# A change to a kernel

A Trainium2 kernel in raw Bass. Each change is traced through the code before it is run; then its result is given, and at the end why.

## The inputs

From the reference program:

~~~python
kernel_name = 'mk_adaln_d2_jaxref_r8_e98f23'
~~~

The reference program's inputs, by name, type and shape:

~~~text
L0_attn_x: float32 [8, 256, 128]
L0_attn_w_q: float32 [128, 1024]
L0_attn_w_kv: float32 [128, 1024]
L0_attn_w_proj: float32 [64, 1]
L0_attn_ln_local_g: float32 [64]
L0_attn_ln_local_b: float32 [64]
L0_attn_ln_global_g: float32 [64]
L0_attn_ln_global_b: float32 [64]
L0_attn_w_out: float32 [1024, 128]
L0_attn_b_out: float32 [128]
L0_ffn_gate_w: float32 [4, 128, 2730]
L0_ffn_gate_b: float32 [4, 2730]
L0_ffn_up_w: float32 [4, 128, 2730]
L0_ffn_up_b: float32 [4, 2730]
L0_ffn_down_w: float32 [4, 2730, 128]
L0_ffn_down_b: float32 [4, 128]
L0_ffn_router_w: float32 [128, 4]
L0_c: float32 [8, 128]
L0_wmod: float32 [128, 768]
L1_attn_Wq: float32 [128, 128]
L1_attn_bq: float32 [128]
L1_attn_Wk: float32 [128, 128]
L1_attn_bk: float32 [128]
L1_attn_Wv: float32 [128, 128]
L1_attn_bv: float32 [128]
L1_attn_Wo: float32 [128, 128]
L1_attn_bo: float32 [128]
L1_attn_rel_bias: float32 [32, 16]
L1_attn_W1: float32 [128, 128]
L1_attn_b1: float32 [128]
L1_attn_W2: float32 [128, 128]
L1_attn_b2: float32 [128]
L1_ffn_Wg: float32 [128, 16]
L1_ffn_w1: float32 [16, 128, 512]
L1_ffn_w2: float32 [16, 512, 128]
L1_c: float32 [8, 128]
L1_wmod: float32 [128, 768]
~~~

## The kernel

This version passes the check below. Parts that the changes do not touch are left out, as marked.

~~~python
from contextlib import ExitStack
import concourse.bass as bass
from concourse import mybir
import numpy as np
F32 = mybir.dt.float32
F32R = mybir.dt.float32r
BF16 = mybir.dt.bfloat16
U32 = mybir.dt.uint32
I32 = mybir.dt.int32
ALU = mybir.AluOpType
ACT = mybir.ActivationFunctionType
X = mybir.AxisListType.X
P = 128
NB, NT, D = 8, 256, 128
TILES = NT // P
TOK = NB * NT
H0, DH0 = 16, 64
HP = H0 // 2
INNER = H0 * DH0
# ... lines 20 to 41 left out
for _name, _width in (("ident", P), ("ones", P), ("before", P), ("mask", MCOLS), ("cosk", TILES * DH0),
                      ("sink", TILES * DH0), ("rotq", 2 * NT), ("segs", TILES * 32), ("iota", SEG),
# ... lines 44 to 47 left out
def constants():
# ... lines 49 to 61 left out
    freq = (1.0 / np.float32(10000.0) ** (np.arange(0, DH0, 2, dtype=np.float32) / np.float32(DH0))).astype(np.float32)
    angle = (np.arange(NT, dtype=np.float32)[:, None] * freq[None, :]).astype(np.float32)
    angle = np.concatenate([angle, angle], 1)
    sign = np.where(np.arange(DH0) < DH0 // 2, -1.0, 1.0)
    cos, sin = np.cos(angle.astype(np.float64)), np.sin(angle.astype(np.float64)) * sign
    put("cosk", cos.reshape(TILES, P, DH0).transpose(1, 0, 2))
    put("sink", sin.reshape(TILES, P, DH0).transpose(1, 0, 2))
    scale = float(DH0) ** -0.5
    both = np.stack([np.tile(cos.T, (2, 1)), np.tile(sin.T, (2, 1))], 1) * scale
# ... lines 71 to 80 left out
class Bank:
# ... lines 82 to 84 left out
    def index(self, name, slot):
        early = [x for x, kind in self.order if kind == "E"]
        late = [x for x, kind in self.order if kind == "L"]
        every = [x for x, _ in self.order]
        ne, nl = len(early), len(late)
        if isinstance(slot, int) and slot <= 0:
            return (slot + 1) * ne + early.index(name)
# ... lines 92 to 120 left out
def known_zero(n):
    return isinstance(n, int) and n <= 0
def layer0_attention(nc, io, keep):
    with ExitStack() as ctx:
        def sb(name, shape, dt=F32):
            return ctx.enter_context(nc.sbuf_tensor(name, shape, dt))
        def sem(name):
            return ctx.enter_context(nc.semaphore(name))
# ... lines 129 to 135 left out
        half = sb("half", [P, TILES * H0])
        wq = sb("wq", [P, 2, INNER])
        wkv = sb("wkv", [P, INNER])
        wout = sb("wout", [P, HP, D])
        wproj = sb("wproj", [P, DH0])
        lng = sb("lng", [P, 4, DH0])
# ... lines 142 to 159 left out
        kvc = sb("kvc", [P, TILES, INNER])
        V = sb("V", [P, 2, TILES, INNER])
        wmod = V[:].rearrange("p a t c -> p (a t c)")[:, 0:12 * D].rearrange("p (l n) -> p l n", l=2)
        modr = kvc[0:NB].rearrange("p t c -> p (t c)")[:, 0:12 * D].rearrange("p (l n) -> p l n", l=2)
        mean = sb("mean", [P, TILES, H0])
        ssq = sb("ssq", [P, TILES, H0])
        krs = sb("krs", [P, TILES, H0])
        lg = sb("lg", [P, TILES, H0])
        seg = sb("seg", [H0, 4, NT])
        segm = sb("segm", [H0, 3, NSEG])
        pk = sb("pk", [P, TILES, H0])
        wk = sb("wk", [P, TILES, INNER])
        gc = sb("gc", [P, 4, DH0])
        gsq = sb("gsq", [P, 4, DH0])
        gst = sb("gst", [P, 3, 4])
        gk = sb("gk", [P, 4, DH0])
        gv = sb("gv", [32, 2, HP, P])
        kT = sb("kT", [P, 2, HP, KW])
# ... lines 178 to 184 left out
        attT = sb("attT", [P, HP, NT])
# ... lines 186 to 190 left out
        h2 = sb("h2", [P, TILES, D])
        h2T = sb("h2T", [P, NT])
        rl = sb("rl", [P, TILES, 8])
        top = sb("top", [P, TILES, 8])
        topi = sb("topi", [P, TILES, 8], U32)
        topf = sb("topf", [P, TILES, 2])
        hot = sb("hot", [P, 2, TILES, E0])
        both = sb("both", [P, TILES, E0])
        seen = sb("seen", [P, TILES + 1, E0])
        pos = sb("pos", [P, TILES, E0])
        hp_ = sb("hotpos", [P, 2, TILES, E0])
        slotf = sb("slotf", [P, 2, TILES])
        ew = sb("ew", [P, 3, TILES])
        tilesf = sb("tilesf", [P, 2 * E0 + 1])
        tilesi = sb("tilesi", [P, E0], I32)
        slot_now = sb("slot_now", [P, 2, TILES], U32)
        slots, mixw = keep["slots"], keep["mixw"]
        S = ctx.enter_context(nc.psum_tensor("S", [P, 2, 512], F32))
        PT = ctx.enter_context(nc.psum_tensor("PT", [P, 2, 512], F32))
        Q = ctx.enter_context(nc.psum_tensor("Q", [P, 512], F32))
        O = ctx.enter_context(nc.psum_tensor("O", [P, 512], F32))
        A0 = ctx.enter_context(nc.psum_tensor("A0", [P, 512], F32))
        A1 = ctx.enter_context(nc.psum_tensor("A1", [P, 512], F32))
        const_in = sem("const_in"); w_in = sem("w_in"); small_in = sem("small_in")
        cast = sem("cast"); half_set = sem("half_set"); gv_zero = sem("gv_zero");
        pt_zero = sem("pt_zero"); seen_zero = sem("seen_zero"); rl_set = sem("rl_set"); zero_set = sem("zero_set")
        silu_c = sem("silu_c"); mod_mm = sem("mod_mm"); mod_step = sem("mod_step"); mod_out = sem("mod_out")
        rel_in = sem("rel_in"); rel_mm = sem("rel_mm"); rel_out = sem("rel_out"); rel_d = sem("rel_d")
        filled = sem("filled"); taken = sem("taken")
        x_in = sem("x_in"); modb_in = (sem("modb_in0"), sem("modb_in1")); wq_in = sem("wq_in")
        ln_step = sem("ln_step")
        ln_rstd = sem("ln_rstd")
        kv_rot = sem("kv_rot")
        kv_a = sem("kv_a"); kv_r = sem("kv_r"); kv_mean = sem("kv_mean"); kv_c = sem("kv_c")
        kv_sq = sem("kv_sq"); kv_ss = sem("kv_ss"); kv_norm = sem("kv_norm")
        lg_mul = sem("lg_mul"); lg_red = sem("lg_red"); seg_step = sem("seg_step"); seg_exp = sem("seg_exp")
        wk_done = sem("wk_done")
        g_step = sem("g_step"); g_sq = sem("g_sq"); g_norm = sem("g_norm")
        gv_in = sem("gv_in")
        q_mm = sem("q_mm"); q_rot = sem("q_rot"); q_sum = sem("q_sum")
        s_mm = sem("s_mm"); s_max = sem("s_max"); s_exp = sem("s_exp")
        pT_mm = sem("pT_mm"); pT_out = sem("pT_out")
        z_recip = sem("z_recip"); p_norm = sem("p_norm"); o_mm = sem("o_mm"); aT_out = sem("aT_out")
        r_step = sem("r_step"); ln2_rstd = sem("ln2_rstd"); h2_done = sem("h2_done")
        t_step = sem("t_step"); t_exp = sem("t_exp"); slot_out = sem("slot_out"); kv_rstd = sem("kv_rstd"); g_rstd = sem("g_rstd")
        scat = sem("scat"); count_mm = sem("count_mm"); count_out = sem("count_out")
        bank0 = Bank(sem("a0_full"), sem("a0_drained"), "kv00:E kv10:E out:L lgT:E h2T:L G:E kT2:E gkT:E pos:L")
        bank1 = Bank(sem("a1_full"), sem("a1_drained"), "hT:E kv01:E kv11:E pkT:E router:L kT0:E kT1:E kT3:E")
        where = {}
        for b, t in ((bank0, A0), (bank1, A1)):
            for name, _ in b.order:
                where[name] = (b, t)
        n_w, n_wq, n_small = 5, 4, 2
        block = ctx.enter_context(nc.Block())
        @block.sync
        def _(sp):
            sp.dma_start(cT[:], io["cT"]).then_inc(small_in, 16)
            sp.dma_start(wmod, io["wmod"].rearrange("l p n -> p l n")).then_inc(small_in, 16)
            sp.dma_start(relb[:], io["rel_bias"]).then_inc(rel_in, 16)
            sp.dma_start(bucket[:], io["bucket"]).then_inc(rel_in, 16)
            sp.dma_start(const[:], io["const"]).then_inc(const_in, 16)
            sp.dma_start(xt[:], io["x"].rearrange("(n p) d -> p n d", p=P)).then_inc(x_in, 16)
            sp.wait_ge(mod_step, 7)
            sp.dma_start(mod_d.rearrange("l b n -> b l n"), modr).then_inc(mod_out, 16)
            sp.dma_start(wkv[:], io["w_kv"]).then_inc(w_in, 16)
            sp.dma_start(wproj[:], io["w_proj"].partition_broadcast(P)).then_inc(w_in, 16)
            sp.dma_start(lng[:], io["ln"].partition_broadcast(P)).then_inc(w_in, 16)
            sp.dma_start(bout[:], io["b_out"].partition_broadcast(P)).then_inc(w_in, 16)
            sp.dma_start(rw[:], io["router_w"]).then_inc(w_in, 16)
# ... lines 260 to 262 left out
            w_halves = io["w_q"].rearrange("p (h s d) -> p h s d", s=2, d=DH0 // 2)
            q_halves = wq[:, 1].rearrange("p (h s d) -> p h s d", s=2, d=DH0 // 2)
# ... lines 265 to 272 left out
            for e in range(E0):
                sp.dma_start(io["list0"][e * TOK:(e + 1) * TOK].rearrange("(p a r) d -> p a (r d)", p=P, r=2), zero[:, None, :].broadcast_to([P, TOK // P // 2, 256])).then_inc(filled, 16)
            sp.dma_start(io["list1"][0:TOK].rearrange("(p a r) d -> p a (r d)", p=P, r=2), zero[:, None, :].broadcast_to([P, TOK // P // 2, 256])).then_inc(filled, 16)
            sp.wait_ge(gv_zero, 1)
            def pooled_values(b, bp):
                sp.wait_ge(g_norm, 3 * (b + 1))
                if not known_zero(b - 1):
                    sp.wait_ge(o_mm, HP * (b - 1))
                take_waits(sp, taken)
                for g in range(4):
                    for e in range(2):
                        sp.dma_start(gv[16 * e:16 * e + 16, bp, 2 * g:2 * g + 2, e * DH0:(e + 1) * DH0],
# ... lines 285 to 294 left out
        def _(pe):
# ... lines 296 to 319 left out
                if t == 0 and n == 0:
                    bank1.wait_emptied(pe, "hT", slot)
                bank, a = use(f"kv{t}{n}", slot)
                pe.matmul(a[:], hT[:, bp, t * P:(t + 1) * P], wkv[:, n * 512:(n + 1) * 512],
                          start=True, stop=True).then_inc(bank.full, 1)
            def lgT_mm(slot, b):
                pe.wait_ge(lg_red, 2 * (b + 1))
                bank, a = use("lgT", slot)
                for k in range(TILES):
                    mm = pe.transpose(a[0:H0, k * P:(k + 1) * P], lg[:, k, :], ident)
                mm.then_inc(bank.full, 1)
            def pkT_mm(slot, b):
                pe.wait_ge(seg_step, SEG_STEPS * (b + 1))
                bank, a = use("pkT", slot)
                take_waits(pe, taken)
                for k in range(TILES):
                    mm = pe.transpose(a[:, k * H0:(k + 1) * H0], seg[:, 2, k * P:(k + 1) * P], ident[0:H0, 0:H0])
                mm.then_inc(bank.full, 1)
            def G_mm(slot, b):
                pe.wait_ge(wk_done, 2 * (b + 1))
                bank, a = use("G", slot)
                for g in range(4):
                    for k in range(TILES):
                        mm = pe.matmul(a[32 * g:32 * g + 32, 0:256], cst("segs")[:, 32 * k:32 * k + 32],
                                       wk[:, k, 256 * g:256 * g + 256], start=(k == 0), stop=(k == TILES - 1))
                mm.then_inc(bank.full, 1)
            def gkT_mm(slot, b):
                pe.wait_ge(g_norm, 3 * (b + 1))
                bank, a = use("gkT", slot)
                for u in range(2):
                    mm = pe.transpose(a[:, u * P:(u + 1) * P], gk[:, 2 * u:2 * u + 2, :], ident)
                mm.then_inc(bank.full, 1)
            def kT_mm(slot, b, bp, c):
                if c == 0:
                    pe.wait_ge(kv_norm, 6 * (b + 1))
                bank, a = use(f"kT{c}", slot)
                for u in range(2):
                    for k in range(TILES):
                        mm = pe.transpose(a[:, u * NT + k * P:u * NT + (k + 1) * P],
                                          V[:, bp, k, (2 * c + u) * P:(2 * c + u + 1) * P], ident)
                mm.then_inc(bank.full, 1)
            def q_proj(n, bp, hp):
                if not known_zero(n):
                    pe.wait_ge(q_rot, n)
                for s in range(2):
                    mm = pe.matmul(Q[:, s * NT:(s + 1) * NT], wq[:, s, hp * P:(hp + 1) * P], hT[:, bp, :],
                                   start=True, stop=True)
                mm.then_inc(q_mm, 1)
            def scores(n, b, bp, hp):
                if hp == 0:
                    bank1.wait_emptied(pe, "kT3", b - 1)
                    bank0.wait_emptied(pe, "gkT", b - 1)
                pe.wait_ge(q_sum, n + 1)
                if not known_zero(n):
                    pe.wait_ge(s_exp, 4 * n)
                for e, at in ((0, 0), (1, SCOLS - P)):
                    pe.matmul(S[:, e, M_AT[e]:SCOLS], identb[:], maskb[:, at:at + SCOLS - M_AT[e]], start=True, stop=False,
                              skip_group_check=True)
                for t, e, to, lo, w in ((1, 0, 0, NSEG, KEYS[1]), (1, 1, 0, 0, KEYS[1]), (0, 0, 0, NSEG, P), (0, 1, 0, 0, KEYS[0]),
                                        (0, 0, P, 0, NSEG)):
                    head = slice(e * DH0, (e + 1) * DH0)
                    mm = pe.matmul(S[:, e, S_AT[t] + to:S_AT[t] + to + w], qr[head, hp % 2, t * P:(t + 1) * P],
                                   kT[head, bp, hp, lo:lo + w], start=False, stop=(t == 0), skip_group_check=True)
                mm.then_inc(s_mm, 1)
            def pT_tr(n, hp):
                pb = hp % 2
                pe.wait_ge(p_norm, n + 1)
                if not known_zero(n):
                    pe.wait_ge(pT_out, n)
# ... lines 389 to 395 left out
            def av(n, b, bp, hp):
# ... lines 397 to 403 left out
                for kt, first, keys in ((0, 0, 0), (1, P, 2 * P)):
                    for e in range(2):
                        head = (2 * hp + e) * DH0
                        mm = pe.matmul(O[e * DH0:(e + 1) * DH0, first:NT], V[:, bp, kt, head:head + DH0],
                                       pT[:, pb, e, keys:keys + NT - first], start=False, stop=(kt == 1), skip_group_check=True)
                mm.then_inc(o_mm, 1)
            def out_mm(slot, b):
                pe.wait_ge(aT_out, 8 * (b + 1))
                bank, a = use("out", slot)
                for t in range(TILES):
                    for hp in range(HP):
                        mm = pe.matmul(a[:, t * P:(t + 1) * P], attT[:, hp, t * P:(t + 1) * P], wout[:, hp, :],
                                       start=(hp == 0), stop=(hp == HP - 1))
# ... lines 417 to 436 left out
            def slot_program(slot, bp):
                heads, early, late, _ = parts(slot)
                np_ = 1 - bp
                for hp in range(HP):
                    n = slot * HP + hp
                    if hp == 0 and early:
# ... lines 443 to 446 left out
                    if isinstance(slot, int) and slot == -1 and hp == HP - 1:
# ... lines 448 to 450 left out
                    if hp < HP - 1 and heads:
                        q_proj(n + 1, bp, hp + 1)
                    if hp == HP - 1 and early:
                        q_proj(n + 1, np_, 0)
# ... lines 455 to 458 left out
                    if early and hp == 7:
                        for c in (2, 3):
                            kT_mm(slot, slot + 1, np_, c)
                    if (late if hp < 2 else heads):
                        av(n - 2, slot if hp > 1 else slot - 1, bp if hp > 1 else np_, (hp - 2) % HP)
                    if last:
                        pT_tr(n - 1, (hp - 1) % HP)
                    if early and hp in (0, 1):
                        for k in range(2):
                            kv_mm(slot, slot + 1, np_, hp, k)
                    if early and hp == 4:
# ... lines 470 to 472 left out
                    if early and hp == 5:
                        pkT_mm(slot, slot + 1)
                    if early and hp == 6:
                        kT_mm(slot, slot + 1, np_, 0)
                        G_mm(slot, slot + 1)
                        kT_mm(slot, slot + 1, np_, 1)
                    if early and hp == 7:
                        gkT_mm(slot, slot + 1)
                    if late and hp == 7:
                        pos_mm(slot, slot - 1)
            over_slots(pe, slot_program)
            pe.wait_ge(t_step, T_STEPS * NB)
            pe.wait_ge(q_rot, NB * HP)
            pe.matmul(Q[:, 0:E0], cst("ones"), seen[:, TILES, :], start=True, stop=True).then_inc(count_mm, 1)
        @block.scalar
        def _(act):
            act.wait_ge(small_in, 16 * n_small)
            act.activation(sT[:], cT[:], ACT.Silu).then_inc(silu_c, 1)
            act.wait_ge(rel_mm, 1)
            act.copy(relt[:], Q[0:H1, :]).then_inc(rel_out, 1)
            def exponentials(n, hp):
                act.wait_ge(s_max, n + 1)
                for t in (1, 0):
                    for e in range(2):
                        act.activation(prob[:, hp % 2, prob_at(t, e):prob_at(t, e) + KEYS[t]],
                                       S[:, e, S_AT[t]:S_AT[t] + KEYS[t]], ACT.Exp,
                                       bias=negmax[:, hp % 2, t, e:e + 1],
                                       accum_out=Z[:, hp % 2, t, e:e + 1]).then_inc(s_exp, 1)
            def normalise(n, pb):
                act.wait_ge(z_recip, n + 1)
                for t in (1, 0):
                    for e in range(2):
# ... lines 505 to 510 stand in the diff
                b, l = slot + 1, slot - 1
                for hp in range(HP):
                    n = slot * HP + hp
                    if early and hp == 0:
                        bank1.wait_full(act, "hT", slot)
                        if not known_zero(b - 1):
                            act.wait_ge(q_mm, HP * (b - 1))
                        act.copy(hT[:, np_, :], A1[:, 0:NT]).then_inc(bank1.drained, 1)
                    last = heads if hp > 0 else late
                    if last:
                        normalise(n - 1, (hp - 1) % 2)
                    if heads:
                        if not (isinstance(n, int) and n < 2):
                            act.wait_ge(pT_mm, n - 1)
                        exponentials(n, hp)
                    if (late if hp < 2 else heads):
                        m = n - 2
                        act.wait_ge(o_mm, m + 1)
                        if late and hp == 2:
                            bank0.wait_full(act, "out", slot)
                        act.copy(attT[:, (hp - 2) % HP, :], O[:, 0:NT]).then_inc(aT_out, 1)
                    if last:
                        m, pb = n - 1, (hp - 1) % 2
                        act.wait_ge(pT_mm, m + 1)
                        if not (isinstance(m, int) and m < 2):
                            act.wait_ge(o_mm, m - 1)
                        act.copy(pT[:, pb, 0, :], PT[:, 0, :])
                        act.copy(pT[:, pb, 1, :], PT[:, 1, :]).then_inc(pT_out, 1)
                    if early and hp in (0, 1):
                        t = hp
                        for k, (bank, a) in enumerate(((bank0, A0), (bank1, A1))):
                            bank.wait_full(act, f"kv{t}{k}", slot)
                            if k == 0 and not known_zero(b):
                                act.wait_ge(kv_r, 2 * b + t - 1)
                            act.copy(kvraw[:, t, k * 512:(k + 1) * 512], a[:]).then_inc(bank.drained, 1)
                    if early and hp in (2, 3):
# ... lines 547 to 552 stand in the diff
                    if late and hp == 4:
                        bank0.wait_full(act, "h2T", slot)
                        if not known_zero(l):
                            bank1_router_read = T_STEPS * (l - 1) + 1
                            act.wait_ge(t_step, bank1_router_read)
                        act.copy(h2T[:], A0[:, 0:NT]).then_inc(bank0.drained, 1)
                    if early and hp == 6:
                        bank0.wait_emptied(act, "G", slot)
                        act.activation(gsq[:], gc[:], ACT.Square).then_inc(g_sq, 1)
                    if late and hp == 7:
                        act.wait_ge(t_step, T_STEPS * l + 4)
                        act.activation(ew[:, 1, :], ew[:, 0, :], ACT.Exp).then_inc(t_exp, 1)
                    if early and hp in (6, 7):
                        for c in ((0, 1) if hp == 6 else (2, 3)):
                            bank, a = where[f"kT{c}"]
                            bank.wait_full(act, f"kT{c}", slot)
                            if c == 0 and not known_zero(b - 1):
                                act.wait_ge(s_mm, HP * (b - 1))
                            act.copy(kT[:, np_, 2 * c:2 * c + 2, NSEG:KEYS[1]],
                                     a[:].rearrange("p (u k) -> p u k", u=2)).then_inc(bank.drained, 1)
            over_slots(act, slot_program)
        @block.vector
        def _(dve):
            dve.memset(PT[:], 0.0).then_inc(pt_zero, 1)
            dve.memset(gv[:], 0.0).then_inc(gv_zero, 1)
            dve.memset(slots[:, NB * TILES:, :], 0)
            dve.memset(seen[:], 0.0).then_inc(seen_zero, 1)
            dve.memset(rl[:], -3.0e38).then_inc(rl_set, 1)
            dve.memset(half[:], -0.5).then_inc(half_set, 1)
            dve.memset(zero[:], 0.0).then_inc(zero_set, 1)
            dve.wait_ge(mod_mm, 1)
            for l in range(2):
# ... lines 585 to 606 left out
            def mods(b, m):
                return modb[:, bass.ds(b, 1), m * D:(m + 1) * D].broadcast_to([P, TILES, D])
# ... lines 609 to 618 left out
                for t in range(TILES):
                    i = dve.bn_aggr(mv[:, t, :], bn[:, t, :])
                i.then_inc(ln_step, 1)
                dve.wait_ge(ln_step, 6 * b + 2)
                dve.tensor_scalar(rs[:], mv[:, :, 1], EPS, None, ALU.add).then_inc(ln_step, 1)
            def layernorm1_end(b):
                dve.wait_ge(ln_rstd, b + 1)
                if not known_zero(b):
                    bank1.wait_emptied(dve, "hT", b - 2)
                xr = rows(xt, b)
                for t in range(TILES):
                    i = dve.tensor_scalar(h[:, t, :], xr[:, t, :], mv[:, t, 0:1], rs[:, t:t + 1], ALU.subtract, ALU.mult)
                i.then_inc(ln_step, 1)
                dve.wait_ge(ln_step, 6 * b + 4)
                dve.tensor_tensor(h[:], h[:], mods(b, MCA), ALU.mult).then_inc(ln_step, 1)
                dve.wait_ge(ln_step, 6 * b + 5)
                dve.tensor_tensor(h[:], h[:], mods(b, MSA), ALU.add).then_inc(ln_step, 1)
            def heads_of(a):
                return a.rearrange("p (h d) -> p h d", d=DH0)
            def kv_rotate(slot, b, t):
                bank0.wait_emptied(dve, f"kv{t}0", slot)
                bank1.wait_emptied(dve, f"kv{t}1", slot)
                if not known_zero(b):
                    dve.wait_ge(wk_done, 2 * b)
                dve.tensor_tensor(heads_of(kvr[:, t, :]), heads_of(kvraw[:, t, :]),
                                  cst("cosk")[:, None, t * DH0:(t + 1) * DH0].broadcast_to([P, H0, DH0]),
                                  ALU.mult).then_inc(kv_a, 1)
                dve.wait_ge(kv_a, 2 * b + t + 1)
                dve.wait_ge(kv_rot, 4 * b + 2 * t + 2)
                dve.tensor_tensor(kvr[:, t, :], kvr[:, t, :], kvs[:, t, :], ALU.add).then_inc(kv_r, 1)
                dve.wait_ge(kv_r, 2 * b + t + 1)
                dve.tensor_reduce(mean[:, t, :], heads_of(kvr[:, t, :]), X, ALU.add).then_inc(kv_mean, 1)
            def kv_center(b, t):
                dve.wait_ge(kv_mean, 2 * b + t + 1)
                if not known_zero(b):
                    dve.wait_ge(kv_norm, 6 * b)
                dve.scalar_tensor_tensor(out=heads_of(kvc[:, t, :]), in0=mean[:, t, :, None].broadcast_to([P, H0, DH0]),
                                         scalar=-1.0 / DH0, in1=heads_of(kvr[:, t, :]), op0=ALU.mult,
                                         op1=ALU.add).then_inc(kv_c, 1)
            def kv_variance(b):
                if not known_zero(b):
                    dve.wait_ge(kv_ss, 3 * b)
                for t in range(TILES):
                    dve.wait_ge(kv_sq, 2 * b + t + 1)
                    dve.tensor_reduce(ssq[:, t, :], heads_of(kvs[:, t, :]), X, ALU.add).then_inc(kv_ss, 1)
                dve.wait_ge(kv_ss, 3 * b + 2)
                dve.tensor_scalar(krs[:], ssq[:], 1.0 / DH0, EPS, ALU.mult, ALU.add).then_inc(kv_ss, 1)
            def logits(b):
                for t in range(TILES):
                    dve.wait_ge(lg_mul, 2 * b + t + 1)
                    dve.tensor_reduce(lg[:, t, :], heads_of(wk[:, t, :]), X, ALU.add).then_inc(lg_red, 1)
            def segment_softmax(slot, b):
                bank0.wait_full(dve, "lgT", slot)
                bank1.wait_emptied(dve, "pkT", slot - 1)
                by_seg = lambda a: a.rearrange("h (g s) -> h g s", s=SEG)
                dve.tensor_reduce(segm[:, 0, :], by_seg(A0[0:H0, 0:NT]), X, ALU.max).then_inc(seg_step, 1)
                dve.wait_ge(seg_step, SEG_STEPS * b + 1)
                dve.tensor_tensor(by_seg(seg[:, 0, :]), by_seg(A0[0:H0, 0:NT]),
                                  segm[:, 0, :, None].broadcast_to([H0, NSEG, SEG]),
                                  ALU.subtract).then_inc(bank0.drained, 1)
            def segment_weights(b):
                by_seg = lambda a: a.rearrange("h (g s) -> h g s", s=SEG)
                dve.wait_ge(seg_exp, b + 1)
                dve.tensor_reduce(segm[:, 1, :], by_seg(seg[:, 1, :]), X, ALU.add).then_inc(seg_step, 1)
                dve.wait_ge(seg_step, SEG_STEPS * b + 2)
                dve.reciprocal(segm[:, 2, :], segm[:, 1, :]).then_inc(seg_step, 1)
                dve.wait_ge(seg_step, SEG_STEPS * b + 3)
                dve.tensor_tensor(by_seg(seg[:, 2, :]), by_seg(seg[:, 1, :]),
                                  segm[:, 2, :, None].broadcast_to([H0, NSEG, SEG]), ALU.mult).then_inc(seg_step, 1)
            def weights_back(slot, b):
                bank1.wait_full(dve, "pkT", slot)
                if not known_zero(b):
                    dve.wait_ge(wk_done, 2 * b)
                dve.tensor_copy(pk[:], A1[:, 0:TILES * H0].rearrange("p (t h) -> p t h", t=TILES))\
                    .then_inc(bank1.drained, 1)
            def first_row_share(slot, bp):
                bank1.wait_emptied(dve, "pkT", slot)
                for t in range(TILES):
                    dve.tensor_tensor(heads_of(wk[:, t, :]), heads_of(kvr[:, t, :]),
                                      pk[:, t, :, None].broadcast_to([P, H0, DH0]), ALU.mult).then_inc(wk_done, 1)
                dve.wait_ge(kv_norm, 4)
                for t in range(TILES):
                    dve.tensor_tensor(heads_of(V[:, bp, t, :]), heads_of(V[:, bp, t, :]),
                                      lng[:, 1, None, :].broadcast_to([P, H0, DH0]), ALU.add).then_inc(kv_norm, 1)
            def pooled_norm(slot, b):
                bank0.wait_full(dve, "G", slot)
                if not known_zero(b):
                    dve.wait_ge(g_norm, 3 * b)
                G4 = heads_of(A0[:, 0:256])
                dve.tensor_reduce(gst[:, 0, :], G4, X, ALU.add).then_inc(g_step, 1)
                dve.wait_ge(g_step, G_STEPS * b + 1)
                dve.scalar_tensor_tensor(out=gc[:], in0=gst[:, 0, :, None].broadcast_to([P, 4, DH0]), scalar=-1.0 / DH0,
                                         in1=G4, op0=ALU.mult, op1=ALU.add).then_inc(bank0.drained, 1)
                dve.wait_ge(g_sq, b + 1)
                dve.tensor_reduce(gst[:, 1, :], gsq[:], X, ALU.add).then_inc(g_step, 1)
                dve.wait_ge(g_step, G_STEPS * b + 2)
                dve.tensor_scalar(gst[:, 2, :], gst[:, 1, :], 1.0 / DH0, EPS, ALU.mult, ALU.add).then_inc(g_step, 1)
            def pooled_keys(slot, b, bp):
                bank0.wait_full(dve, "gkT", slot)
                if not known_zero(b - 1):
                    dve.wait_ge(s_mm, HP * (b - 1))
                for at in (0, KEYS[1]):
                    for u in range(2):
                        i = dve.tensor_copy(kT[:, bp].rearrange("p (g u) k -> p g u k", u=2)[:, :, u, at:at + NSEG],
                                            A0[:, u * P:(u + 1) * P].rearrange("p (g s) -> p g s", g=4)[:, :, 0:NSEG])
                i.then_inc(bank0.drained, 1)
            def residual(slot, b):
                bank0.wait_full(dve, "out", slot)
                if not known_zero(b):
                    dve.wait_ge(r_step, R_STEPS * b)
                dve.tensor_tensor(res[:], A0[:, 0:NT].rearrange("p (t d) -> p t d", t=TILES),
                                  bout[:, None, :].broadcast_to([P, TILES, D]), ALU.add).then_inc(bank0.drained, 1)
                bank0.wait_emptied(dve, "out", slot)
                dve.tensor_tensor(res[:], res[:], mods(b, MGA), ALU.mult).then_inc(r_step, 1)
                dve.wait_ge(r_step, R_STEPS * b + 1)
                dve.tensor_tensor(rows(x1, b), rows(xt, b), res[:], ALU.add).then_inc(r_step, 1)
# ... lines 735 to 768 left out
            def choose(slot, b):
# ... lines 770 to 786 left out
                for k in range(2):
                    i = dve.tensor_tensor(hot[:, k], cst("iota")[:, None, 0:E0].broadcast_to([P, TILES, E0]),
                                          topf[:, :, k:k + 1].broadcast_to([P, TILES, E0]), ALU.is_equal)
# ... lines 790 to 797 left out
            def list_places(slot, b):
                T = T_STEPS * b
                bank0.wait_full(dve, "pos", slot)
                dve.scalar_tensor_tensor(out=pos[:], in0=cst("iota")[:, None, 0:E0].broadcast_to([P, TILES, E0]),
# ... lines 802 to 820 left out
            def slot_program(slot, bp):
                heads, early, late, norm = parts(slot)
                np_ = 1 - bp
                b, l = slot + 1, slot - 1
                for hp in range(HP):
                    n = slot * HP + hp
                    last = heads if hp > 0 else late
                    m, pb = n - 1, (hp - 1) % 2
                    if early and hp == 5:
# ... lines 830 to 840 left out
                    if (heads if hp < HP - 1 else early):
                        rotate_queries(n + 1, (hp + 1) % 2)
                    if early and hp in (1, 2):
# ... lines 844 to 847 left out
                    if early and hp == 3:
# ... lines 849 to 852 left out
                    if early and hp == 4:
# ... lines 854 to 856 left out
                    if early and hp == 5:
                        weights_back(slot, b)
                    if early and hp == 5 and known_zero(b):
                        first_row_share(slot, np_)
# ... lines 861 to 866 left out
                    if early and hp == 6:
# ... lines 868 to 870 left out
                    if early and hp == 7:
                        pooled_keys(slot, b, np_)
# ... lines 873 to 900 left out
                dve.wait_ge(count_out, 3 + e)
                dve.tensor_tensor(tilesf[:, E0 + e + 1:E0 + e + 2], tilesf[:, E0 + e:E0 + e + 1], tilesf[:, e:e + 1],
                                  ALU.add).then_inc(count_out, 1)
            dve.wait_ge(count_out, 3 + E0)
            dve.tensor_copy(keep["ntiles"][:], tilesf[:]).then_inc(count_out, 1)
        @block.gpsimd
        def _(pool):
            pool.wait_ge(w_in, 16 * n_w)
            pool.wait_ge(const_in, 16)
            pool.wait_ge(half_set, 1)
            def heads_of(a):
                return a.rearrange("p (h d) -> p h d", d=DH0)
            def per_head(a):
                return a[:, None, :].broadcast_to([P, H0, DH0])
            def swap_rotate(slot, b, t):
                bank0.wait_emptied(pool, f"kv{t}0", slot)
                bank1.wait_emptied(pool, f"kv{t}1", slot)
                if not known_zero(b):
                    pool.wait_ge(kv_ss, 3 * b)
                to = kvs[:, t, :].rearrange("p (h s d) -> p h s d", s=2, d=DH0 // 2)
                of = kvraw[:, t, :].rearrange("p (h s d) -> p h s d", s=2, d=DH0 // 2)
                for s in range(2):
                    at = t * DH0 + s * 32
                    pool.tensor_tensor(to[:, :, s, :], of[:, :, 1 - s, :],
                                       cst("sink")[:, None, at:at + 32].broadcast_to([P, H0, 32]), ALU.mult).then_inc(kv_rot, 1)
            def logit_products(b, t):
                pool.wait_ge(kv_r, 2 * b + t + 1)
                if not known_zero(b):
                    pool.wait_ge(g_step, G_STEPS * b)
                pool.tensor_tensor(heads_of(wk[:, t, :]), heads_of(kvr[:, t, :]), per_head(wproj[:]), ALU.mult).then_inc(lg_mul, 1)
            def normalise(b, bp):
                pool.wait_ge(kv_ss, 3 * (b + 1))
# ... lines 933 to 944 stand in the diff
                                       ALU.mult).then_inc(kv_norm, 1)
                if not known_zero(b):
                    for t in range(TILES):
                        pool.wait_ge(kv_norm, 6 * b + 3 + t)
                        pool.tensor_tensor(heads_of(V[:, bp, t, :]), heads_of(V[:, bp, t, :]), per_head(lng[:, 1, :]),
                                           ALU.add).then_inc(kv_norm, 1)
            def weigh(slot, b):
                bank1.wait_emptied(pool, "pkT", slot)
                for t in range(TILES):
                    pool.wait_ge(lg_red, 2 * b + t + 1)
                    pool.tensor_tensor(heads_of(wk[:, t, :]), heads_of(kvr[:, t, :]),
                                       pk[:, t, :, None].broadcast_to([P, H0, DH0]), ALU.mult).then_inc(wk_done, 1)
            def normalise_pooled(slot, b):
                pool.wait_ge(g_step, G_STEPS * (b + 1))
                pool.tensor_tensor(gst[:, 2, :], gst[:, 2, :], half[:, 0:4], ALU.pow).then_inc(g_rstd, 1)
                pool.wait_ge(g_rstd, b + 1)
                if not known_zero(b):
                    pool.wait_ge(gv_in, 128 * b)
                    bank0.wait_emptied(pool, "gkT", slot - 1)
                pool.tensor_tensor(gk[:], gc[:], gst[:, 2, :, None].broadcast_to([P, 4, DH0]), ALU.mult).then_inc(g_norm, 1)
                for k, op in ((2, ALU.mult), (3, ALU.add)):
                    pool.wait_ge(g_norm, 3 * b + k - 1)
                    pool.tensor_tensor(gk[:], gk[:], lng[:, k, None, :].broadcast_to([P, 4, DH0]), op).then_inc(g_norm, 1)
            def slot_program(slot, bp):
                heads, early, late, norm = parts(slot)
                np_ = 1 - bp
                b, l = slot + 1, slot - 1
                for hp in range(HP):
                    n = slot * HP + hp
                    if early and hp in (1, 2):
                        swap_rotate(slot, b, hp - 1)
                        logit_products(b, hp - 1)
                    if late and hp == 2:
                        pool.wait_ge(r_step, R_STEPS * l + 5)
                        pool.tensor_tensor(rs2[:], rs2[:], half[:, 0:TILES], ALU.pow).then_inc(ln2_rstd, 1)
                    if early and hp == 3:
                        normalise(b, np_)
                    if norm and hp == 4:
                        pool.wait_ge(ln_step, 6 * (slot + 2) + 3)
                        pool.tensor_tensor(rs[:], rs[:], half[:, 0:TILES], ALU.pow).then_inc(ln_rstd, 1)
                    if early and hp == 5 and not known_zero(b):
                        weigh(slot, b)
                    if early and hp == 6:
# ... lines 988 to 1009 left out
def layer0_experts(nc, io, keep):
    LAG, BUFS = 3, 4
    with ExitStack() as ctx:
# ... lines 1013 to 1016 left out
        def sem(name):
            return ctx.enter_context(nc.semaphore(name))
# ... lines 1019 to 1083 left out
        def _(pe):
# ... lines 1085 to 1101 left out
            def down(n, d):
                w, b = slice(d * P, (d + 1) * P), d % BUFS
# ... lines 1104 to 1108 left out
            def tile(e, t, n, first):
                pe.wait_ge(x_lo, n + 1)
                for c in range(CH0):
# ... lines 1112 to 1114 left out
                    w = slice(c * P, (c + 1) * P)
# ... lines 1116 to 1134 left out
        def _(act):
# ... lines 1136 to 1150 left out
            def split_high(e, n, c):
                if c < CH0 and c % 2 == 0:
                    wait_weights(act, n, e, c)
                    w = slice(c * P, (c + 1) * P)
# ... lines 1155 to 1197 left out
        def _(dve):
            dve.wait_ge(bias_in, 32)
            def split_weights(e, n, c):
                if c >= CH0:
                    return
                w = slice(c * P, (c + 1) * P)
# ... lines 1204 to 1274 left out
def layer1_attention(nc, io, keep):
    with ExitStack() as ctx:
# ... lines 1277 to 1280 left out
        def sem(name):
            return ctx.enter_context(nc.semaphore(name))
# ... lines 1283 to 1308 left out
        V = sb("V_1", [P, 2, 2, D])
# ... lines 1310 to 1349 left out
        pT_mm = sem("pT_mm"); recip = sem("recip"); p_done = sem("p_done"); pT_out = sem("pT_out"); B_mm = sem("B_mm"); B_out = sem("B_out"); o_mm = sem("o_mm")
# ... lines 1351 to 1403 left out
        def _(pe):
# ... lines 1405 to 1433 left out
            def av(n, slot, b, bp, u):
# ... lines 1435 to 1440 left out
                for e in range(2):
                    hh = 2 * pair + e
                    to = qb * D + hh * DH1
                    for kb in range(2):
                        mm = pe.matmul(O[bp][:, to:to + DH1], pT[:, u % 2, (2 * e + kb) * P:(2 * e + kb + 1) * P],
                                       V[:, bp, kb, hh * DH1:(hh + 1) * DH1], start=(kb == 0), stop=(kb == 1), skip_group_check=True)
                mm.then_inc(o_mm, 1)
# ... lines 1448 to 1517 left out
        def _(act):
# ... lines 1519 to 1521 left out
            def slot_program(slot, bp):
                heads, E, A, Bp = phases(slot)
                np_ = 1 - bp
                b, l, m = slot + 1, slot - 1, slot - 2
                for u in range(UNITS):
# ... lines 1527 to 1536 left out
                    if (heads if u >= 2 else A):
                        act.wait_ge(pT_mm, n - 1)
                        if not (isinstance(n, int) and n < 4):
                            act.wait_ge(o_mm, n - 3)
# ... lines 1541 to 1581 left out
                    if E and u == 11:
# ... lines 1583 to 1585 left out
                        act.copy(qn[:, np_, :].rearrange("p (r c) -> p r c", c=16), by_position(qkvs[:, Q_, :])).then_inc(reord, 1)
# ... lines 1587 to 1589 left out
                    if E and u == 13:
                        bankE.wait_full(act, "vT", slot)
                        if not known_zero(b - 1):
                            act.wait_ge(o_mm, UNITS * (b - 1))
                        act.copy(V[:, np_].rearrange("p k f -> p (k f)"), TE[:, 0:NT]).then_inc(bankE.drained, 1)
            over_rows(act, slot_program)
        @block.gpsimd
        def _(pool):
# ... lines 1598 to 1608 left out
            def slot_program(slot, bp):
                heads, E, A, Bp = phases(slot)
                np_ = 1 - bp
# ... lines 1612 to 1614 left out
                for u in range(UNITS):
# ... lines 1616 to 1635 left out
                    if E and u in (11, 12, 14, 15):
# ... lines 1637 to 1643 left out
                        for e in range(4):
                            hh = 4 * g + e
                            op = pool.tensor_tensor(kpad[:, np_, hh, :].rearrange("p (r c) -> p r c", c=16),
                                                    qkvs[:, K_, :].rearrange("p (c r) -> p r c", r=16),
                                                    cst("headmask")[:, hh:hh + 1, None].broadcast_to([P, 16, 16]), ALU.mult)
# ... lines 1649 to 1653 left out
        def _(dve):
# ... lines 1655 to 1657 left out
            def mods(b, m):
                return modb[:, bass.ds(b, 1), m * D:(m + 1) * D].broadcast_to([P, TILES, D])
# ... lines 1660 to 1680 left out
            def step_e(slot, b, k):
# ... lines 1682 to 1692 left out
                if k == 1:
                    weights = keep["mixw"][:, bass.ds(b * TILES, TILES), :]
                    op = dve.tensor_tensor(ya[:], ya[:], weights[:, :, :, None].broadcast_to([P, TILES, 2, D]), ALU.mult)
                elif k == 2:
                    op = dve.tensor_tensor(mixed[:], ya[:, :, 0, :], ya[:, :, 1, :], ALU.add)
                elif k == 3:
                    op = dve.tensor_tensor(mixed[:], mixed[:], modg[:, bass.ds(b, 1), :].broadcast_to([P, TILES, D]), ALU.mult)
# ... lines 1700 to 1713 left out
                elif k == 11:
                    op = dve.tensor_tensor(rows(hk, b), h[:], b2[:, 0:1, :].broadcast_to([P, TILES, D]), ALU.add)
                op.then_inc(dE, 1)
            def step_a(slot, l, lp, k):
                if k == 1:
                    dve.wait_ge(o_mm, UNITS * (l + 1))
# ... lines 1720 to 1746 left out
                elif k == 6:
                    op = dve.tensor_tensor(ab[:], a[:], b2[:, 1:2, :].broadcast_to([P, TILES, D]), ALU.add)
# ... lines 1749 to 1755 left out
            iota = cst("iota")[:, None, :].broadcast_to([P, TILES, E1])
            LOC, VALID, NEAR, BACK, AWAY = range(5)
            def step_b(slot, m, k):
# ... lines 1759 to 1799 left out
                elif k == 11:
                    op = dve.tensor_tensor(lm[:], rl[:], top[:, :, 0:1].broadcast_to([P, TILES, E1]), ALU.subtract)
                elif k == 12:
                    op = dve.tensor_tensor(hot[:], iota, topf[:, :, None].broadcast_to([P, TILES, E1]), ALU.is_equal)
# ... lines 1804 to 1899 left out
def layer1_experts(nc, io, keep):
    CH = HID1 // P
    with ExitStack() as ctx:
# ... lines 1903 to 1906 left out
        def sem(name):
            return ctx.enter_context(nc.semaphore(name))
# ... lines 1909 to 2001 left out
        def _(dve):
# ... lines 2003 to 2011 left out
            dve.tensor_tensor(gate[:].rearrange("p (b t) d -> p b t d", t=TILES), modg[:, :, None, :].broadcast_to([P, NB, TILES, D]),
                              factor[:, :, :, None].broadcast_to([P, NB, TILES, D]), ALU.mult).then_inc(gated, 1)
            dve.wait_ge(gated, 1)
            for k in range(PARTS):
                part = slice(k * PART, (k + 1) * PART)
# ... lines 2017 to 2036 left out
def layout(nc, inputs):
    a = {k: np.ascontiguousarray(v) for k, v in inputs.items()}
    laid = {
# ... lines 2040 to 2044 left out
        "w_proj": a["L0_attn_w_proj"].reshape(DH0),
# ... lines 2046 to 2098 left out
~~~

## The check

Each version is built for the chip and then run in the instruction-level simulator with its race detector on. The run must end, and the outputs must be finite and agree with the reference within bounds. A version can fail by a data race, a semaphore race, a deadlock, NaN or inf, wrong values, a read of memory that it has not written, or a refusal by the build. The simulator fills memory that was never written with NaN and refuses most reads of bytes that still belong to an earlier tile. The race detector takes semaphore waits and drains, with what follows from them, as order. Queue order serves between TensorE's matmuls and transposes, except in the row-tile case below; on another engine it does not order a compute instruction's write after an earlier compute instruction's read, whatever the distance. It also counts as data races, when nothing orders them, two engines on one PSUM bank and 32-partition quadrant, reads included; two matmuls from different row tiles of one tiling mode into one bank and quadrant; and two Pool instructions in which different Q7 cores both read or both write the same 16 partitions, the cores being counted from each operand's start partition. A wait on an engine's compute instruction covers its earlier compute instructions. Most reads of SBUF or PSUM bytes last written under another tensor's name are refused, padding included.

## Change 1, to the kernel above

~~~diff
--- before.py
+++ after.py
@@ -505,6 +505,14 @@
                         part = prob[:, pb, prob_at(t, e):prob_at(t, e) + KEYS[t]]
                         i = act.activation(part, part, ACT.Copy, scale=rZ[:, pb, t, e:e + 1])
                 i.then_inc(p_norm, 1)
+            def scale_values(b, bp, t):
+                act.wait_ge(kv_rstd, b + 1)
+                if not known_zero(b - 1):
+                    act.wait_ge(o_mm, HP * (b - 1))
+                for h in range(H0):
+                    head = slice(h * DH0, (h + 1) * DH0)
+                    i = act.activation(V[:, bp, t, head], kvc[:, t, head], ACT.Copy, scale=krs[:, t, h:h + 1])
+                i.then_inc(kv_norm, 1)
             def slot_program(slot, bp):
                 heads, early, late, _ = parts(slot)
                 np_ = 1 - bp
@@ -547,6 +555,8 @@
                         t = hp - 2
                         act.wait_ge(kv_c, 2 * b + t + 1)
                         act.activation(kvs[:, t, :], kvc[:, t, :], ACT.Square).then_inc(kv_sq, 1)
+                    if early and hp in (3, 4):
+                        scale_values(b, np_, hp - 3)
                     if early and hp == 4:
                         bank0.wait_emptied(act, "lgT", slot)
                         act.activation(seg[:, 1, :], seg[:, 0, :], ACT.Exp).then_inc(seg_exp, 1)
@@ -933,12 +943,6 @@
                 pool.tensor_tensor(krs[:].rearrange("p t h -> p (t h)"), krs[:].rearrange("p t h -> p (t h)"),
                                    half[:],
                                    ALU.pow).then_inc(kv_rstd, 1)
-                pool.wait_ge(kv_rstd, b + 1)
-                if not known_zero(b - 1):
-                    pool.wait_ge(o_mm, HP * (b - 1))
-                for t in range(TILES):
-                    pool.tensor_tensor(heads_of(V[:, bp, t, :]), heads_of(kvc[:, t, :]),
-                                       krs[:, t, :, None].broadcast_to([P, H0, DH0]), ALU.mult).then_inc(kv_norm, 1)
                 for t in range(TILES):
                     pool.wait_ge(kv_norm, 6 * b + 1 + t)
                     pool.tensor_tensor(heads_of(V[:, bp, t, :]), heads_of(V[:, bp, t, :]), per_head(lng[:, 0, :]),
~~~

### Trace

**Step 1. The diff, hunk by hunk.**
- Hunk 1 adds `scale_values(b, bp, t)` on ScalarE. It waits on `kv_rstd` and `o_mm`, runs 16 ACTIVATE copies of `kvc[:, t, head]` into `V[:, bp, t, head]` with scale `krs[:, t, h:h+1]`, and has one `kv_norm` increment, on the last.
- Hunk 2 calls it at `hp in (3, 4)` with t = 0 and 1, after the Square and before the segment exponential.
- Hunk 3 removes from Pool's `normalise` the waits `kv_rstd, b + 1` and `o_mm, HP * (b - 1)`, and the two multiplies `kvc * krs` into `V` with one `kv_norm` increment each.

**Step 2. Operands of the new instruction.** Each ACTIVATE reads a [128, 64] fp32 slice of `kvc` in SBUF, writes a [128, 64] fp32 slice of `V` in SBUF, and takes a [128, 1] `krs` column as scale. The Trainium skill (ScalarE: Activation LUTs) allows per-partition pointer operands for scale. H0 * DH0 = 16 * 64 = 1024, so one t is covered fully. Legal.

**Step 3. Does ScalarE get `krs` in its final state?** DVE writes `krs` in `kv_variance`, whose third `kv_ss` increment gives 3(b+1). Pool waits `kv_ss, 3 * (b + 1)`, raises it to the power and increments `kv_rstd`. ScalarE waits `kv_rstd, b + 1`. For b = 0 that is 1, for b = 7 it is 8. The chain also covers `kvc`: DVE wrote it before the Squares that feed `kv_sq`, and `kv_variance` waits for those. Closed by `act.wait_ge(kv_rstd, b + 1)`.

**Step 4. Can that wait deadlock?** Pool needs `kv_ss` 3(b+1), which needs `kv_sq` 2b+2. The second Square is issued at hp 3, just above `scale_values` in the ScalarE program. So for b = 0 both Squares, at hp 2 and hp 3, are queued before the new wait. Nothing in that chain needs ScalarE's later work in the printed lines. Some DVE lines at hp 3 are left out, so their extra waits cannot be checked. No cycle is visible.

**Step 5. Overwriting old data.** `V[:, bp]` held batch b-2. Its last reader is `av`, counted by `o_mm`; ScalarE waits `HP * (b - 1)`, for b = 2 that is 8, batch 0's heads. For b = 0 the bytes may hold `wmod`, read by the modulation matmuls. DVE waits `mod_mm, 1` before its later work, and `kv_rstd` follows from that work, so the order is inherited. For `krs` and `kvc` of the next batch, DVE's `kv_center` waits `kv_norm, 6 * b`; reaching 6b needs all six increments of earlier batches, ScalarE's two included, and `kv_variance` comes after it. Closed.

**Step 6. Who now increments `kv_norm`?** Before the change, for b = 0, Pool did 1 and 2 by scaling, then 3 and 4 by the gain multiply, with DVE adding 5 and 6. Now the four are:
- ScalarE scale t = 0
- ScalarE scale t = 1
- Pool gain t = 0
- Pool gain t = 1

The total per batch is still 6, so the end waits `6 * (b + 1)` in `kT_mm` and `kv_norm, 4` in `first_row_share` still need every increment before them. The intermediate waits are another matter.

**Step 7. The intermediate waits at b = 0.** Pool runs `pool.wait_ge(kv_norm, 6 * b + 1 + t)`.
- t = 0: wait for 1. Only ScalarE's t = 0 can be first, because ScalarE's increments are in order and Pool's own come after this wait. The wait is sound.
- Pool then multiplies `V[:, bp, 0, :]` by `lng` and its `.then_inc(kv_norm, 1)` raises the count.
- t = 1: wait for 2. Two increments can supply the second count: ScalarE's scale of t = 1, or Pool's own gain multiply of t = 0.

Does anything order ScalarE's t = 1 increment before Pool's t = 0 increment? Pool's only link to ScalarE is the wait for 1. ScalarE's t = 1 group waits `kv_rstd, 1`, already passed, and for b = 0 has no `o_mm` wait. Nothing makes either side hold for the other. The wait for 2 is ambiguous.

**Step 8. Which one arrives first in practice?** In slot -1, with no heads running, ScalarE goes from the t = 0 group to the t = 1 group at once. Sixteen ACTIVATEs of 64 elements with a pointer scale cost about 186 + 93 + 53 = 332 ns each, less about 93 ns overlap, near 3.8 µs in all. Pool's [128, 1024] two-input multiply at about 2.6 cycles per element at 1.2 GHz is near 2.2 µs. Pool's own increment probably comes first, the count is 2, and the wait for 2 passes while ScalarE is still writing `V[:, bp, 1, :]`. Pool then reads and rewrites those bytes, a data race as well.

**Step 9. A middle and a last trip.** For b = 3 the waits are 19 and 20. With heads active, ScalarE's t = 1 group sits in hp 4 behind normalise, exponentials, the `attT` copy and the `pT` copies, so the gap is larger. Pool's t = 0 multiply gives 20 and opens the wait. For b = 7 the values are 43 and 44, the same. The later waits `6 * b + 3 + t` are also weakened: 6b+3 can be met by Pool gain 0, Pool gain 1 and scale 0, with scale 1 still missing.

**Step 10. Correction to a possible escape.** "A wait on an engine's compute instruction covers its earlier compute instructions" does not help, since the wait for 2 has to cover a later ScalarE instruction. Pool program order does not help either: it orders only Pool's own increments.

**Step 11. Removed Pool waits.** `kv_rstd` and `o_mm` are inherited through the ScalarE increment for t = 0. For t = 1 the missing scale wait matters, but ScalarE's t = 0 group already made the `o_mm` wait. No separate fault arises.

**Step 12. Ranking.** The root fault is the shared count on `kv_norm`: already at b = 0, Pool's wait for 2 can be met by its own increment or by ScalarE's, on every schedule. The unordered access to `V[:, bp, 1, :]` follows after that wait passes. The ambiguous wait is met first, so a semaphore race is the forecast, with a data race on `V` as the near alternative.

Verdict before the run: it fails with a semaphore race (chance of passing: 3 in 100).

### Result

The version failed with a semaphore race.

~~~text
SemaphoreRace: Pool (I-5709) waits for semaphore $133 kv_norm >= 2, which can be met by Pool (I-5707) (incremented it to 2) and also by Activation (I-2380) (incremented it to 3): on hardware the wait may pass after either.
~~~

## Trying a fix

Step 7 found it: Pool's `kv_norm >= 2` at b = 0, t = 1 is met by Pool's own t = 0 gain (I-5707, to 2) or ScalarE's t = 1 scale (I-2380, to 3). Pool must count both scales before its first gain.

~~~diff
--- before.py
+++ after.py
@@ -944,6 +944,6 @@
                                    half[:],
                                    ALU.pow).then_inc(kv_rstd, 1)
-                for t in range(TILES):
-                    pool.wait_ge(kv_norm, 6 * b + 1 + t)
+                pool.wait_ge(kv_norm, 6 * b + 2)
+                for t in range(TILES):
                     pool.tensor_tensor(heads_of(V[:, bp, t, :]), heads_of(V[:, bp, t, :]), per_head(lng[:, 0, :]),
                                        ALU.mult).then_inc(kv_norm, 1)
~~~

Only the two ScalarE scales can raise the count from 6b to 6b + 2, so both slices of `V` are ready before either gain. The gains then make 6b + 3 and 6b + 4, which also mends the bias waits `6 * b + 3 + t`; the total stays 6. ScalarE's scales need nothing from Pool after `kv_rstd`, so no cycle appears. A fault hidden behind the first, or a left-out DVE wait, remains a small risk. Chance of passing: 90 in 100.

The patched version passed the check.

The run confirms the cause and that both placements work in the simulator; the patched version was not run on a chip. The patch cures the fault but orders one pair more than the data needs: Pool's t = 0 gain now waits for ScalarE's t = 1 scale, so that overlap is given up. The forecast's "no cycle appears" rested partly on left-out DVE lines; the run found none.

## Why change 1 failed

The deciding rule is the one the message applies: a wait must be met by one definite set of increments; here, where each adds 1, an increment that Pool's wait did not count would be safe only if it were ordered after the wait or after the counted increments. Before the change Pool alone made the first four `kv_norm` increments of b = 0, in program order, so each count had one maker.

A chip could be harmed too (not run). Pool may pass while ScalarE still writes `V[:, bp, 1, :]`. The Trainium skill's architecture page calls unsynchronised access by two engines to one memory a real hazard.

The trace in hindsight. The forecast before the first run was right, and step 7 decided it. Steps 8 and 9 hold when recounted: 19 and 20 for b = 3, 43 and 44 for b = 7, about 3.8 µs for ScalarE's group and 2.2 µs for Pool's multiply. In the simulated run Pool's increment came first, as step 8 guessed; its times were not measured.

The second fault named, the unordered access to `V[:, bp, 1, :]`, is closed in the patched version, because `6 * b + 2` needs both scales before either gain. Step 4 rested on left-out DVE lines, and step 5's inherited order for `wmod` on left-out modulation lines. The pass of the patched version, which keeps the scaling on ScalarE at both places, settles those doubts for the simulator only.

To carry over. When part of a chain moves to another engine but keeps incrementing the same semaphore, list who can supply each count at every intermediate wait. A wait that can be met without the other engine's increment no longer proves that engine's work is done, even if the batch total is unchanged. An increment ordered after the wait, or after the increments that the wait counts, does no harm.
